# A change to a kernel

A Trainium2 kernel in raw Bass. Each change is traced through the code before it is run; then its result is given, and at the end why.

## The inputs

From the reference program:

~~~python
kernel_name = 'mk_adaln_d1_jaxref_r4_66eb12'
_drawn_inputs = setup_inputs
def setup_inputs(seed: int=0):
    np.random.seed(seed)
    _w = jnp.asarray
    def _L0_attn_setup():
        import jax, jax.numpy as jnp
        import numpy as np
        D_MODEL = 256
        N_HEADS = 16
        TOP_FACTOR = 5
        key = jax.random.key(seed)
        ks = jax.random.split(key, 9)
        B, L, D = (2, 1024, D_MODEL)
        s = 0.02
        return {'x': jax.random.normal(ks[0], (B, L, D), dtype=jnp.float32), 'Wq': jax.random.normal(ks[1], (D, D), dtype=jnp.float32) * s, 'bq': jnp.zeros((D,), dtype=jnp.float32), 'Wk': jax.random.normal(ks[2], (D, D), dtype=jnp.float32) * s, 'bk': jnp.zeros((D,), dtype=jnp.float32), 'Wv': jax.random.normal(ks[3], (D, D), dtype=jnp.float32) * s, 'bv': jnp.zeros((D,), dtype=jnp.float32), 'Wo': jax.random.normal(ks[4], (D, D), dtype=jnp.float32) * s, 'bo': jnp.zeros((D,), dtype=jnp.float32)}
    _L0_attn_in = _L0_attn_setup()
    def _L0_ffn_setup():
        import jax, jax.numpy as jnp
        import numpy as np
        H, F, E, TOPK = (256, 1024, 8, 2)
        B, S = (4, 256)
        key = jax.random.key(seed)
        ks = jax.random.split(key, 7)
        s_h = 1.0 / np.sqrt(H)
        s_f = 1.0 / np.sqrt(F)
        return {'x': jax.random.normal(ks[0], (B, S, H), dtype=jnp.float32), 'router_w': jax.random.uniform(ks[1], (H, E), jnp.float32, -s_h, s_h), 'router_b': jax.random.uniform(ks[2], (E,), jnp.float32, -s_h, s_h), 'w1': jax.random.uniform(ks[3], (E, H, F), jnp.float32, -s_h, s_h), 'b1': jax.random.uniform(ks[4], (E, F), jnp.float32, -s_h, s_h), 'w2': jax.random.uniform(ks[5], (E, F, H), jnp.float32, -s_f, s_f), 'b2': jax.random.uniform(ks[6], (E, H), jnp.float32, -s_f, s_f)}
    _L0_ffn_in = _L0_ffn_setup()
    _L0_c = _w((lambda *s: np.random.randn(*s).astype(np.float32) * 0.05)(2, 256))
    _L0_wmod = _w((lambda *s: np.random.randn(*s).astype(np.float32) * 0.05)(256, 6 * 256) * 256 ** (-0.5))
    _d = {'L0_attn_x': _L0_attn_in['x'], 'L0_attn_Wq': _L0_attn_in['Wq'], 'L0_attn_bq': _L0_attn_in['bq'], 'L0_attn_Wk': _L0_attn_in['Wk'], 'L0_attn_bk': _L0_attn_in['bk'], 'L0_attn_Wv': _L0_attn_in['Wv'], 'L0_attn_bv': _L0_attn_in['bv'], 'L0_attn_Wo': _L0_attn_in['Wo'], 'L0_attn_bo': _L0_attn_in['bo'], 'L0_ffn_router_w': _L0_ffn_in['router_w'], 'L0_ffn_router_b': _L0_ffn_in['router_b'], 'L0_ffn_w1': _L0_ffn_in['w1'], 'L0_ffn_b1': _L0_ffn_in['b1'], 'L0_ffn_w2': _L0_ffn_in['w2'], 'L0_ffn_b2': _L0_ffn_in['b2'], 'L0_c': _L0_c, 'L0_wmod': _L0_wmod}
    _x0 = _d['L0_attn_x']
    _d['L0_attn_x'] = jax.random.normal(jax.random.fold_in(jax.random.key(seed), 1), (2, 2048, 256), dtype=_x0.dtype)
    del _x0
    return _d
def setup_inputs(seed=0):
    import zlib
    import numpy as np
    out = dict(_drawn_inputs(seed))
    spreads = {'L0_attn_bq': (0.0, 0.8),
     'L0_attn_bk': (0.0, 2.0),
     'L0_attn_bv': (0.0, 0.8),
     'L0_attn_bo': (0.0, 0.321)}
    factors = {'L0_attn_Wq': 8.0,
     'L0_attn_Wk': 8.0,
     'L0_attn_Wv': 8.0,
     'L0_attn_Wo': 8.0,
     'L0_ffn_router_b': 6.604,
     'L0_ffn_b1': 26.458,
     'L0_ffn_b2': 8.0}
    for name, (base, spread) in spreads.items():
        noise = np.random.default_rng([zlib.crc32(name.encode()), seed]).standard_normal(out[name].shape)
        drawn = base * np.exp(spread * noise) if base else spread * noise
        out[name] = jnp.asarray(drawn.astype(out[name].dtype))
    for name, factor in factors.items():
        out[name] = (out[name] * factor).astype(out[name].dtype)
    return out
~~~

## The kernel

This version passes the check below. Parts that the changes do not touch are left out, as marked.

~~~python
from contextlib import ExitStack
import concourse.bass as bass
from concourse import mybir
F32 = mybir.dt.float32
BF16 = mybir.dt.bfloat16
F16 = mybir.dt.float16
I32 = mybir.dt.int32
U32 = mybir.dt.uint32
ALU = mybir.AluOpType
ACT = mybir.ActivationFunctionType
AX = mybir.AxisListType.X
P = 128
B, L, D = 2, 2048, 256
# ... lines 14 to 16 left out
TPB = L // P
NT = B * TPB
KD = D // P
TOP = L // 5
TOPE = TOP + TOP % 2
QT = -(-TOP // P)
# ... lines 23 to 28 left out
PARTS = 3
# ... lines 30 to 34 left out
E, F, TOPK = 8, 1024, 2
# ... lines 36 to 43 left out
TILES = WHOLE + UNITS // SUB
COLS = TILES * SUB
SPLIT = UNITS // SUB
ROWS = B * L
HW = D + TOPK
WSCALE = 256.0
def wait(eng, sem, value):
    if isinstance(value, int) and value <= 0:
        return
    eng.wait_ge(sem, value)
# ... lines 54 to 58 left out
    def sem(name):
        sems.append(nc.alloc_semaphore(f"{block}_{name}"))
        return sems[-1]
# ... lines 62 to 65 left out
def pipeline(eng, stages, trips=NT):
    lag = len(stages) - 1
    def step(q, c):
        for s, stage in enumerate(stages):
# ... lines 70 to 73 left out
    head = (lag + 6) // 4
# ... lines 75 to 80 left out
    for c in range(lag):
# ... lines 82 to 86 left out
def raw_of(io, i):
    e, c = divmod(i, PIECES)
# ... lines 89 to 93 left out
def weight_part(cst, i, part):
    e, c = divmod(i, PIECES)
    if c < 2:
        return cst["w1"][:, e, c, part, :]
    return cst["w2"][:, e, (c - 2) * FB // 2:(c - 1) * FB // 2, part, :]
class Chain:
    def __init__(self, eng, sem, base=0):
        self.eng, self.sem, self.base, self.n = eng, sem, base, 0
# ... lines 102 to 105 left out
def setup_block(nc, ctx, io, cst):
    with ExitStack() as own:
        sb, ps, sem = places(nc, own, "setup")
# ... lines 109 to 113 left out
        wt = sb("wt", [P, KD, 3 * D], F32)
        sat = sb("sat", [P, KD, B], F32)
        ca1 = sb("ca1", [P, KD, B], F32)
        satb = sb("satb", [P, KD, B, P], F32)
        bias = sb("bias", [P, 2 * D], F32)
        bkt = sb("bkt", [P, KD], F32)
        p_w = [ps(f"p_w{i}", [P, 512], F32) for i in range(3)]
        p_s = ps("p_s", [P, 2, KD, B], F32)
        p_bias = [ps(f"p_bias{b}", [P, 512], F32) for b in range(B)]
        p_bk = ps("p_bk", [P, KD, B], F32)
        c_here, scale_here, bias_here = sem("c_here"), sem("scale_here"), sem("bias_here")
# ... lines 125 to 130 stand in the diff
        wv = io["wmod"].rearrange("(k p) n -> p k n", p=P)
        with nc.Block() as block:
            @block.sync
            def _(sp):
# ... lines 135 to 143 left out
            def _(act):
                for i, w in enumerate(("Wq", "Wv", "Wk")):
                    act.dma_start(wnat[:, i, :, :], io[w].rearrange("(m p) i -> p m i", p=P)).then_inc(w_here[i], 16)
                for i, b in enumerate(("bq", "bv")):
                    act.dma_start(bias[:, i * D:(i + 1) * D], io[b].rearrange("(a n) -> a n", a=1).broadcast_to([P, D])).then_inc(bias_here, 16)
                with nc.allow_non_contiguous_dma(reason="256 elements of the bias of K"):
                    act.dma_start(bkt[:, :], io["bk"].rearrange("(k p) -> p k", p=P)).then_inc(bias_here, 16)
                act.wait_ge(c_here, 16 * KD)
                act.activation(c_exp[:, :], c_in[:, :], ACT.Exp, scale=-1.0).then_inc(exp_done, 1)
# ... lines 153 to 158 stand in the diff
                step = Chain(pool, g_step)
                pool.memset(cst["eps"][:, :], EPS).then_inc(const_done, 1)
                step(pool.memset(cst["ident"][:, :], 0.0))
                pool.affine_select(out=cst["ident"][:, :], in_=cst["ident"][:, :], compare_op=ALU.not_equal, fill=1.0,
# ... lines 163 to 175 left out
            def _(pe):
                pe.wait_ge(const_done, 3)
                for i in range(3):
# ... lines 179 to 183 left out
                    if i == 0:
                        pe.wait_ge(scale_here, 16)
                        pe.wait_ge(silu_done, 1)
                        for s in range(2):
                            for m in range(KD):
                                for k in range(KD):
                                    last = pe.matmul(p_s[:, s, m, :], wmod[:, k, s * D + m * P:s * D + (m + 1) * P], silu[:, k * B:(k + 1) * B], start=(k == 0), stop=(k == KD - 1))
                        last.then_inc(s_ps, 1)
                pe.wait_ge(satb_done, 1)
                pe.wait_ge(wt_done, 2)
                for b in range(B):
                    for k in range(KD):
                        last = pe.matmul(p_bias[b][:, :], satb[:, k, b, :], wt[:, k, 0:2 * D], start=(k == 0), stop=(k == KD - 1))
                    last.then_inc(bias_ps, 1)
                pe.wait_ge(wt_done, 3)
                for oc in range(KD):
                    for k in range(KD):
                        last = pe.matmul(p_bk[:, oc, :], wt[:, k, 2 * D + oc * P:2 * D + (oc + 1) * P], sat[:, k, :], start=(k == 0), stop=(k == KD - 1))
                last.then_inc(bk_ps, 1)
            @block.vector
            def _(dve):
                step = Chain(dve, v_step)
                dve.wait_ge(exp_done, 1)
                step(dve.tensor_scalar(c_den[:, :], c_exp[:, :], 1.0, None, ALU.add))
                step(dve.reciprocal(c_exp[:, :], c_den[:, :]))
                dve.tensor_tensor(silu[:, :], c_in[:, :], c_exp[:, :], ALU.mult).then_inc(silu_done, 1)
# ... lines 210 to 224 stand in the diff
                    dve.tensor_tensor(cst["biasb"][:, b, :], p_bias[b][:, :], bias[:, :], ALU.add)
                dve.wait_ge(bk_ps, 1)
                dve.tensor_tensor(cst["bkb"][:, :, :], p_bk[:, :, :], bkt[:, :].unsqueeze(2).broadcast_to([P, KD, B]), ALU.add)
def project_block(nc, ctx, io, cst):
    with ExitStack() as own:
        sb, ps, sem = places(nc, own, "project")
        R, BLK = 4, 4
        NB = NT // BLK
        st = sb("st", [P, BLK, 6], F32)
        mv = [sb(f"mv{i}", [P, BLK, 2], F32) for i in range(2)]
# ... lines 235 to 241 stand in the diff
        sq = [sb(f"sq{i}", [P, D], F32) for i in range(2)]
        yk = [sb(f"yk{i}", [P, 512], F32) for i in range(KD)]
        krest = [sb(f"krest{i}", [P, 512], F32) for i in range(KD)]
        k3 = [[sb(f"k3{i}{oc}", [P, PARTS, 512], BF16) for oc in range(KD)] for i in range(2)]
        sgn = sb("sgn", [P, B, D], F32)
        mag = sb("mag", [P, B, D], F32)
        p_h = [ps(f"p_h{i}", [P, 512], F32) for i in range(2)]
        p_qv = [ps(f"p_qv{i}", [P, 2 * D], F32) for i in range(2)]
        p_k = [ps(f"p_k{i}", [P, 512], F32) for i in range(KD)]
# ... lines 251 to 257 stand in the diff
            sem("k_ps"), sem("yk_done"), sem("kpart0_done"), sem("krest_done"), sem("kpart1_done"), sem("kpart2_done"))
        q_saved, k_saved = cst["q_saved"], cst["k_saved"]
        last_y, last_first, last_rest, last_second, last_third = (
            [sem(f"last_y{oc}") for oc in range(KD)], [sem(f"last_first{oc}") for oc in range(KD)], sem("last_rest"), sem("last_second"), sem("last_third"))
        x, mod, wtb, biasb, bkb = cst["x"], cst["mod"], cst["wtb"], cst["biasb"], cst["bkb"]
        q3v = io["q3_d"][0:B * L * H, :].rearrange("(t p h) w -> t p (h w)", p=P, h=H)
        def unrolled(stages):
            for step in range(NT + len(stages) - 1):
                for s, stage in enumerate(stages):
                    if stage is not None and 0 <= step - s < NT:
                        stage(step - s)
        def last_of_block(stage):
            return lambda t: stage(t // BLK) if t % BLK == BLK - 1 else None
        def save_parts(eng, j, oc):
            b, l0 = divmod(j * 512, L)
            n0 = b * H + oc * (P // HD)
            for r in range(PARTS):
                eng.dma_start(io["k3_d"][n0:n0 + P // HD, r, :, l0:l0 + 512], k3[j % 2][oc][:, r, :]).then_inc(k_saved[j % 2], 16)
        with nc.Block() as block:
            @block.sync
            def _(sp):
# ... lines 279 to 281 left out
                def save_k(j):
                    if j == NB - 1:
# ... lines 284 to 286 left out
                    for oc in range(KD):
                        sp.wait_ge(kpart2_done, KD * j + oc + 1)
                        save_parts(sp, j, oc)
                unrolled([None, None, None, None, None, None, None, None, save_q, None, None, last_of_block(save_k)])
            @block.vector
            def _(dve):
                def stats(j):
                    dve.wait_ge(cst["x_here"][j], 16)
                    for i in range(BLK):
                        last = dve.bn_stats(st[:, i, :], x[:, BLK * j + i, :])
                    last.then_inc(st_done, 1)
                    dve.wait_ge(st_done, j + 1)
                    for i in range(BLK):
                        last = dve.bn_aggr(mv[j % 2][:, i, :], st[:, i, :])
# ... lines 301 to 323 stand in the diff
                row = lambda j: mod[:, :, j * D:(j + 1) * D]
                FIX = 5
                def modulation(t):
# ... lines 327 to 329 left out
                    for at, j in ((FIX + 1, 0), (FIX + 5, 3)):
                        if t == at:
                            wait(dve, fixed, 1 if j else 0)
                            dve.tensor_scalar(sgn[:, :, :], row(j), 0.0, 2.0, ALU.is_ge, ALU.mult).then_inc(signs, 1)
                        if t == at + 1:
                            dve.scalar_tensor_tensor(out=mag[:, :, :], in0=row(j), scalar=-1.0, in1=row(j), op0=ALU.mult, op1=ALU.max).then_inc(sizes, 1)
                        if t == at + 2:
                            dve.wait_ge(signs, 1 + (j > 0))
                            dve.tensor_scalar(sgn[:, :, :], sgn[:, :, :], -1.0, None, ALU.add).then_inc(centred, 1)
                        if t == at + 3:
                            dve.wait_ge(sizes, 1 + (j > 0))
                            dve.wait_ge(centred, 1 + (j > 0))
# ... lines 342 to 354 stand in the diff
                        dve.wait_ge(last_first[oc], 1)
                        dve.tensor_tensor(krest[oc][:, :], yk[oc][:, :], k3[(NB - 1) % 2][oc][:, 0, :], ALU.subtract).then_inc(last_rest, 1)
                    for oc in range(KD):
                        dve.wait_ge(last_second, oc + 1)
                        dve.tensor_tensor(k3[(NB - 1) % 2][oc][:, 2, :], krest[oc][:, :], k3[(NB - 1) % 2][oc][:, 1, :], ALU.subtract).then_inc(last_third, 1)
                last_keys()
            @block.gpsimd
            def _(pool):
                def heads(a):
                    return a[:, :].rearrange("p (h d) -> p h d", h=H)
                def second(t):
                    pool.wait_ge(part0_done, t + 1)
                    wait(pool, part2_done, t - R + 1)
                    pool.tensor_tensor(heads(rest[t % R]), heads(y[t % R]), q3[t % 8][:, :, 1, :], ALU.subtract).then_inc(rest_done, 1)
                def third(t):
                    pool.wait_ge(part1_done, t + 1)
                    pool.tensor_tensor(q3[t % 8][:, :, 3, :], heads(rest[t % R]), q3[t % 8][:, :, 2, :], ALU.subtract).then_inc(part2_done, 1)
                def second_k(j):
                    for oc in range(KD if j < NB - 1 else 0):
                        pool.wait_ge(yk_done, KD * j + oc + 1)
                        pool.wait_ge(kpart0_done, KD * j + oc + 1)
                        wait(pool, kpart2_done, KD * (j - 1) + oc + 1)
                        pool.tensor_tensor(krest[oc][:, :], yk[oc][:, :], k3[j % 2][oc][:, 0, :], ALU.subtract).then_inc(krest_done, 1)
                def third_k(j):
                    for oc in range(KD if j < NB - 1 else 0):
                        pool.wait_ge(kpart1_done, KD * j + oc + 1)
                        pool.tensor_tensor(k3[j % 2][oc][:, 2, :], krest[oc][:, :], k3[j % 2][oc][:, 1, :], ALU.subtract).then_inc(kpart2_done, 1)
                unrolled([None, None, None, None, None, second, third, last_of_block(second_k), None, last_of_block(third_k)])
            @block.scalar
            def _(act):
                def deviation(j):
# ... lines 386 to 396 stand in the diff
                    act.wait_ge(y_done, t + 1)
                    wait(act, q_saved[t % 8], 16 * (t // 8))
                    act.activation(q3[t % 8][:, :, 0:2, :], y[t % R][:, :].rearrange("p (h d) -> p h d", h=H).unsqueeze(2).broadcast_to([P, H, 2, HD]), ACT.Copy).then_inc(part0_done, 1)
                    wait(act, norm_done, t - 1)
                    act.activation(sq[t % 2][:, :], y[t % R][:, :], ACT.Square).then_inc(sq_done, 1)
                def second(t):
                    act.wait_ge(rest_done, t + 1)
                    act.activation(q3[t % 8][:, :, 2, :], rest[t % R][:, :].rearrange("p (h d) -> p h d", h=H), ACT.Copy).then_inc(part1_done, 1)
                def first_k(j):
                    b = j * BLK // TPB
# ... lines 407 to 422 stand in the diff
                            act.wait_ge(last_rest, oc + 1)
                            act.activation(k3[j % 2][oc][:, 1, :], krest[oc][:, :], ACT.Copy).then_inc(last_second, 1)
                        act.wait_ge(last_third, KD)
                        save_parts(act, j, 1)
                        return
                    for oc in range(KD):
                        act.wait_ge(krest_done, KD * j + oc + 1)
                        act.activation(k3[j % 2][oc][:, 1, :], krest[oc][:, :], ACT.Copy).then_inc(kpart1_done, 1)
                deviation(0)
# ... lines 432 to 461 stand in the diff
                    b, c = divmod(i, 2)
                    wait(pe, mod_done, i - 1)
                    for k in range(KD):
                        last = pe.matmul(p_mod[i % 2][:, :], cst["silub"][:, k * B + b, :], cst["wmod"][:, k, (c + 1) * 512:(c + 2) * 512], start=(k == 0), stop=(k == KD - 1))
                    last.then_inc(mod_ps, 1)
                unrolled([None, turn_h, None, project, last_of_block(project_k)])
def select_block(nc, ctx, io, cst):
    with ExitStack() as own:
        sb, ps, sem = places(nc, own, "select")
# ... lines 471 to 483 left out
        cnt = sb("cnt", [P, 3], F16)
        tot = sb("tot", [P, 4], F32)
        room = sb("room", [P, 1], F32)
        same, before = cst["same"], cst["before"]
# ... lines 488 to 492 left out
        ramp = sb("ramp", [P, TPB * GH, SLOT_L], F16)
        token = sb("token", [P, TPB], F16)
# ... lines 495 to 513 left out
        WR = 4
        wraw = [half2[:, 2 * (WR + i) * WCH:2 * (WR + i + 1) * WCH].bitcast(F32) for i in range(WR)]
        w_here, whi_done, scaled_done, wlo_done = [sem(f"w_here{i}") for i in range(WR)], sem("whi_done"), sem("scaled_done"), sem("wlo_done")
        WFIRST, WLAST = 0, E * PIECES // 2
        W, CLEARS = D, 8
        attn = io["attn_d"][0:B * L * H, :].rearrange("r d -> (r d)").rearrange("(c p a w) -> c p a w", c=CLEARS, p=P, w=W)
        with nc.Block() as block:
            @block.sync
            def _(sp):
                for c in range(CLEARS):
                    sp.dma_start(attn[c], cst["zero"][:, 0:W].unsqueeze(1).broadcast_to([P, NT // CLEARS, W])).then_inc(cleared, 16)
                for i in range(8):
                    sp.wait_ge(cst["q_saved"][i], 16 * NT // 8)
                for i in range(2):
                    sp.wait_ge(cst["k_saved"][i], 16 * KD * PARTS * (NT // 4) // 2)
# ... lines 529 to 543 left out
            def _(pool):
# ... lines 545 to 563 left out
                for i in range(WFIRST, WLAST):
                    pool.wait_ge(scaled_done, i - WFIRST + 1)
                    pool.tensor_tensor(weight_part(cst, i, 1), raw_tile(wraw[i % WR], i), weight_part(cst, i, 0), ALU.subtract).then_inc(wlo_done, 1)
            @block.scalar
            def _(act):
                for i in range(WFIRST, WLAST):
                    act.wait_ge(w_here[i % WR], 16 * ((i - WFIRST) // WR + 1))
                    act.activation(weight_part(cst, i, 0), raw_tile(wraw[i % WR], i), ACT.Copy, scale=WSCALE).then_inc(whi_done, 1)
                    act.wait_ge(whi_done, i - WFIRST + 1)
                    act.activation(raw_tile(wraw[i % WR], i), raw_tile(wraw[i % WR], i), ACT.Copy, scale=WSCALE).then_inc(scaled_done, 1)
                act.wait_ge(lanes_ready, 1)
                for g in range(GN):
                    act.activation(lane1[:, g, :, :, :], lanef[:, :, g * GH:(g + 1) * GH].unsqueeze(3).broadcast_to([P, TPB, GH, SLOT_L]), ACT.Copy).then_inc(spread_done, 1)
# ... lines 577 to 677 left out
def attend_block(nc, ctx, io, cst):
    with ExitStack() as own:
        sb, ps, sem = places(nc, own, "attend")
# ... lines 681 to 731 left out
        with nc.Block() as block:
            @block.sync
            def _(sp):
                def load_k(n, u):
                    wait(sp, b_ps, TPB * (n - U + 1))
                    rows = io["k3_d"][bass.ds(n, 1)].rearrange("a r d l -> (a r d) l")
                    for at, count in STACK_K:
                        sp.dma_start(kt[u][at * HD:(at + count) * HD, :], rows[0:count * HD, :]).then_inc(k_here[u], 16)
                steps(sp, load_k)
            @block.gpsimd
            def _(pool):
# ... lines 743 to 760 left out
                def turn(n, at):
                    wait(pool, a_done, min(NA * (n + 1) + TURNS[at], NA * N))
# ... lines 763 to 853 left out
            def _(act):
                def queries(n, u):
                    act.wait_ge(q_ps, n + 1)
                    wait(act, b_ps, TPB * (n - U + 1))
                    act.activation(qt[u][0:KR, 0:TOP], q_bank[0:KR, 0:TOP], ACT.Copy).then_inc(q_done, 1)
                def max_rows(n, u):
                    act.wait_ge(mrow_ps, n + 1)
                    act.activation(qt[u][KR:KR + 2, 0:TOP], p_mb[KR:KR + 2, 0:TOP], ACT.Copy).then_inc(mrow_done, 1)
                def probability(n, j):
                    act.wait_ge(b_ps, TPB * n + j + 1)
                    wait(act, pv_ps, GRP * (n - 1) + j // GRP + 1)
                    act.activation(prob[:, j, :], tile_bank(j)[:, 0:TOP], ACT.Exp, scale=SCALE).then_inc(prob_done, 1)
                def products(n):
                    act.wait_ge(pv_ps, GRP * (n + 1))
                    wait(act, out_ps, n)
                    act.activation(pvs[:, :], p_o[:, 0:TOP], ACT.Copy).then_inc(pvs_done, 1)
# ... lines 870 to 998 left out
def route_block(nc, ctx, io, cst):
    with ExitStack() as own:
# ... lines 1001 to 1010 left out
        sb, ps, sem = places(nc, tiles, "route")
# ... lines 1012 to 1017 left out
        at = [sb(f"at{i}", [P, D], F32) for i in range(2)]
# ... lines 1019 to 1022 left out
        mv = [sb(f"mv2{i}", [P, 2], F32) for i in range(4)]
        sd = [sb(f"sd2{i}", [P, 1], F32) for i in range(2)]
        rstd = [sb(f"rstd2{i}", [P, 1], F32) for i in range(2)]
        p_t = [ps(f"p_t{i}", [P, 512], F32) for i in range(2)]
        p_y = [ps(f"p_y{i}", [P, 512], F32) for i in range(2)]
        p_h = [ps(f"p_h{i}", [P, 512], F32) for i in range(2)]
# ... lines 1029 to 1038 left out
        whi_done, wlo_done = [sem(f"whi_done{i}") for i in range(2)], [sem(f"wlo_done{i}") for i in range(2)]
        w_here = [sem(f"w_here{i}") for i in range(2)]
        WFIRST = E * PIECES // 4
# ... lines 1042 to 1047 left out
        def part_of(t, c, part):
            at = bass.ds(WFIRST + t // 4, 1)
# ... lines 1050 to 1053 left out
        wt_ps, wt_done, res_step, norm_step = sem("wt_ps"), sem("wt_done"), sem("res_step"), sem("norm_step")
# ... lines 1055 to 1059 left out
        with nc.Block() as block:
            @block.sync
            def _(sp):
                LATE = 8
                def load(t, c):
# ... lines 1065 to 1070 left out
                    if c % 2:
                        wait(sp, wlo_done[c // 2], t // 4)
                        at = bass.ds(WFIRST + t // 4, 1)
# ... lines 1074 to 1140 left out
            def _(pool):
# ... lines 1142 to 1157 left out
                def scatter_last(c):
                    n, g = N - 1, GN - 1
                    rows, at = (cst["otail"][:, g, :], cst["tidx"][:, g:g + 1]) if c == QT - 1 else (cst["outs"][n % 2][:, c, :], cst["idx"][:, n, c:c + 1])
                    pool.indirect_dma_start(out=io["attn_d"], out_offset=bass.IndirectOffsetOnAxis(ap=at, axis=0), in_=rows, in_offset=None).then_inc(scattered, 16)
                def bias(t, c):
# ... lines 1163 to 1175 left out
            def _(dve):
# ... lines 1177 to 1191 left out
                def low_part(t, c):
                    if c % 2:
                        dve.wait_ge(whi_done[c // 2], t // 4 + 1)
                        dve.scalar_tensor_tensor(out=part_of(t, c, 1), in0=piece(c), scalar=WSCALE, in1=part_of(t, c, 0),
                                                 op0=ALU.mult, op1=ALU.subtract).then_inc(wlo_done[c // 2], 1)
                def normal(t, c):
# ... lines 1198 to 1201 left out
                    dve.tensor_scalar(xn[c % 2][:, :], x2[c][:, :], mv[c][:, 0:1], rstd[c % 2][:, 0:1], ALU.subtract, ALU.mult).then_inc(xn_done, 1)
# ... lines 1203 to 1207 left out
        with ExitStack() as mine:
# ... lines 1209 to 1234 left out
            whole, first, wends, limit = (sb(x_, [P, E], F32) for x_ in ("whole", "first", "wends", "limit"))
# ... lines 1236 to 1250 left out
            with nc.Block() as block:
# ... lines 1252 to 1258 left out
                def _(act):
# ... lines 1260 to 1262 left out
                    for g in range(GROUPS):
                        if g >= SPREAD:
                            act.activation(col1[:, g, :, :], flat(colf)[:, g * GE:(g + 1) * GE].unsqueeze(2).broadcast_to([P, GE, COLS]), ACT.Copy).then_inc(col_spread, 1)
                        act.activation(lane1[:, g, :, :], flat(lanef)[:, g * GE:(g + 1) * GE].unsqueeze(2).broadcast_to([P, GE, P]), ACT.Copy).then_inc(lane_spread, 1)
                @block.tensor
                def _(pe):
# ... lines 1269 to 1271 left out
                    pe.matmul(pm[:, NT * E:2 * NT * E], full[:, :], hot, start=True, stop=True).then_inc(rank_ps, 1)
# ... lines 1273 to 1283 left out
                def _(dve):
# ... lines 1285 to 1297 left out
                    dve.tensor_tensor(dl[:, :], m[1][:, :], m[0][:, :], ALU.subtract).then_inc(dl_done, 1)
# ... lines 1299 to 1389 left out
def expert_block(nc, ctx, io, cst):
    with ExitStack() as own:
        sb, ps, sem = places(nc, own, "expert")
# ... lines 1393 to 1408 left out
        x_ps, xhi_done, xlo_done, h_ps, relu_done, hhi_done, hlo_done, y_ps, y_done = (
            sem("x_ps"), sem("xhi_done"), sem("xlo_done"), sem("h_ps"), sem("relu_done"), sem("hhi_done"), sem("hlo_done"), sem("y_ps"), sem("y_done"))
# ... lines 1411 to 1420 left out
        def steps(eng, body):
            first, last = SPLIT + 1, TILES - 2
# ... lines 1423 to 1437 left out
        with nc.Block() as block:
            @block.sync
            def _(sp):
                def fetch(j):
                    e = [expert_of(sp, j, True, s) for s in range(SUB)]
                    for g in range(G):
                        if not isinstance(j, int) or j > 0:
                            sp.wait_ge(h_ps, G * (j - 1) + g + 1)
# ... lines 1446 to 1454 left out
            def _(pool):
# ... lines 1456 to 1463 left out
                def scatter(j, u, split):
                    wait(pool, y_saved[1 - u], 16 * SUB * ((j + u) // 2))
                    for s in range(SUB):
                        pool.wait_ge(y_done, SUB * j + (s + 1 if split or isinstance(j, int) and j == TILES - 1 else SUB))
# ... lines 1468 to 1482 left out
            def _(pe):
# ... lines 1484 to 1491 left out
                def hidden(j, u, g, e, split):
# ... lines 1493 to 1511 left out
                    last.then_inc(h_ps, 1)
                def output(j, u, g, e, split):
                    s, half = divmod(g, 2)
                    if half == 0:
                        wait(pe, y_done, SUB * j + s - SUB + 1)
# ... lines 1517 to 1549 left out
            def _(act):
                def high(j, u):
                    act.wait_ge(x_ps, j + 1)
                    wait(act, h_ps, G * (j - 1))
                    act.activation(xhi[u][:, :, :], p_x[:, :, :], ACT.Copy).then_inc(xhi_done, 1)
                def body(j, u, split, was_split):
                    e = [expert_of(act, j, split, s) for s in range(SUB if split else 1)]
                    width = P if split else MT
                    for g in range(G):
                        act.wait_ge(h_ps, G * j + g + 1)
# ... lines 1560 to 1569 left out
                def late(j, s):
                    wait(act, gbr_done, SUB * (j - 1) + s + 1)
                    act.activation(gbp[s][:, :], gb(1), ACT.Copy, scale=cst["batch"][:, 1, bass.ds(SUB * j + s, 1)]).then_inc(gbp_done, 1)
# ... lines 1573 to 1577 left out
            def _(dve):
                def finish(j, u, s, split):
# ... lines 1580 to 1585 left out
                    dve.scalar_tensor_tensor(out=ys[u][:, s, :], in0=p_2[s][:, 0:D], scalar=1.0 / WSCALE, in1=b2, op0=ALU.mult, op1=ALU.add).then_inc(low_done if split else sum_done, 1)
                    if split:
                        dve.wait_ge(low_done, SUB * j + s + 1)
                        dve.scalar_tensor_tensor(out=ys[u][:, s, :], in0=p_2[s][:, D:2 * D], scalar=1.0 / WSCALE, in1=ys[u][:, s, :], op0=ALU.mult, op1=ALU.add).then_inc(sum_done, 1)
                    dve.wait_ge(gbp_done, SUB * j + s + 1)
                    wait(dve, y_done, SUB * (j - 1) + s + 1)
# ... lines 1592 to 1594 left out
                    dve.scalar_tensor_tensor(out=ys[u][:, s, :], in0=ys[u][:, s, :], scalar=gate[u][:, s:s + 1], in1=gbr[s][:, :], op0=ALU.mult, op1=ALU.mult).then_inc(y_done, 1)
# ... lines 1596 to 1598 left out
                def low(j, u):
                    dve.wait_ge(xhi_done, j + 1)
                    dve.tensor_tensor(xlo[u][:, :, :], p_x[:, :, :], xhi[u][:, :, :], ALU.subtract).then_inc(xlo_done, 1)
                def gates(j, u):
# ... lines 1603 to 1605 left out
                    wait(dve, y_done, SUB * (j - 1))
                    dve.tensor_reduce(gate[u][:, :], both[u][:, :, :], AX, ALU.add).then_inc(gate_done, 1)
                def body(j, u, split, was_split):
                    if has(j + 2):
                        rows_of(j + 2, u)
                    for g in range(G):
# ... lines 1612 to 1615 left out
                        dve.tensor_tensor(hlo[u][:, 2 * g:2 * g + 2, :], hr[g % 2][:, :, :], hhi[u][:, 2 * g:2 * g + 2, :], ALU.subtract).then_inc(hlo_done, 1)
                        if g == 1 and has(j + 1):
                            low(j + 1, 1 - u)
# ... lines 1619 to 1624 left out
                low(0, 0)
# ... lines 1626 to 1629 left out
def build_program(nc, io):
    with ExitStack() as ctx:
        sb = lambda name, shape, dt: ctx.enter_context(nc.sbuf_tensor(name, shape, dt))[:]
# ... lines 1633 to 1636 left out
        cst = dict(ident=sb("ident", [P, P], F32), identb=sb("identb", [P, P], BF16), eps=sb("eps", [P, 1], F32))
        cst.update(mod=sb("mod", [P, B, 4 * D], F32), idx=sb("idx", [P, N, QT - 1], U32), tidx=sb("tidx", [P, N // 4], U32))
        with ExitStack() as att:
            persist = lambda name, shape: ctx.enter_context(nc.sbuf_tensor(name, shape, F32))
            cst.update(outs=[persist(f"outs{i}", [P, QT - 1, HD]) for i in range(2)], otail=persist("otail", [P, N // 4, HD]))
            with ExitStack() as pre:
                right = lambda name, shape, dt: pre.enter_context(nc.sbuf_tensor(name, shape, dt, side="right"))[:]
                cst.update(v=att.enter_context(nc.sbuf_tensor("v", [P, TPB, B, D], F32, side="right"))[:])
                cst.update(same=right("same", [P, P], F16), before=right("before", [P, P], F16))
                _, _, kept = places(nc, pre, "kept")
                cst.update(q_saved=[kept(f"q_saved{i}") for i in range(8)], k_saved=[kept(f"k_saved{i}") for i in range(2)])
                cst.update(nrm=right("nrm", [P, TPB, B, H], F32), zero=right("zero", [P, B * L * D // (P * NT)], F32))
                with ExitStack() as early:
                    sb = lambda name, shape, dt: early.enter_context(nc.sbuf_tensor(name, shape, dt))[:]
# ... lines 1651 to 1657 stand in the diff
                cst.update(w1=sb("w1", [P, E, KD, 2, F], F16), w2=sb("w2", [P, E, FB, 2, D], F16), wo=sb("wo", [P, KD, D], F32), bo=sb("bo", [P, D], F32),
                           rw=sb("rw", [P, KD, E], F32), rb=sb("rb", [P, E], F32), b1n=sb("b1n", [E * FB, P], F32), b2=sb("b2", [P, E, D], F32))
                select_block(nc, ctx, io, cst)
            attend_block(nc, ctx, io, cst)
        sb = lambda name, shape, dt: ctx.enter_context(nc.sbuf_tensor(name, shape, dt))[:]
        cst.update(b1t=sb("b1t", [P, E * FB], F32),
                   take=sb("take", [P, COLS], U32), drop=sb("drop", [P, COLS], U32), pick=sb("pick", [P, COLS, TOPK], F32), batch=sb("batch", [P, B, COLS], F32), expert=sb("expert", [P, JOBS], I32))
# ... lines 1665 to 1684 left out
~~~

## The check

Each version is built for the chip and then run in the instruction-level simulator with its race detector on. The run must end, and the outputs must be finite and agree with the reference within bounds. A version can fail by a data race, a semaphore race, a deadlock, NaN or inf, wrong values, a read of memory that it has not written, or a refusal by the build. The simulator fills memory that was never written with NaN and refuses most reads of bytes that still belong to an earlier tile.

## Change 1, to the kernel above

~~~diff
--- before.py
+++ after.py
@@ -125,6 +125,7 @@
         w_here = [sem(f"w_here{i}") for i in range(3)]
         exp_done, silu_done, const_done, g_step, v_step = sem("exp_done"), sem("silu_done"), sem("const_done"), sem("g_step"), sem("v_step")
         s_ps, s_done, satb_done, wt_ps, wt_done, wtb_done = sem("s_ps"), sem("s_done"), sem("satb_done"), sem("wt_ps"), sem("wt_done"), sem("wtb_done")
+        whi_done = sem("whi_done")
         bias_ps, bk_ps, bias_done = sem("bias_ps"), sem("bk_ps"), sem("bias_done")
         wmod, x = cst["wmod"], cst["x"]
         xv = io["x"].rearrange("b (t p) d -> p (b t) d", p=P)
@@ -153,6 +154,10 @@
                 for i in range(3):
                     act.wait_ge(wt_ps, i + 1)
                     act.activation(wt[:, :, i * D:(i + 1) * D], p_w[i][:, :].rearrange("p (k n) -> p k n", k=KD), ACT.Copy).then_inc(wt_done, 1)
+                    act.wait_ge(s_done, 2)
+                    for b in range(B):
+                        for k in range(KD):
+                            act.activation(cst["wtb"][:, b, k, 0, i * D:(i + 1) * D], wt[:, k, i * D:(i + 1) * D], ACT.Copy, scale=ca1[:, k, b:b + 1]).then_inc(whi_done, 1)
             @block.gpsimd
             def _(pool):
                 pool.memset(cst["zero"][:, :], 0.0)
@@ -210,15 +215,16 @@
                 dve.wait_ge(silu_done, 1)
                 dve.tensor_copy(cst["silub"][:, :, :], silu[:, :].unsqueeze(2).broadcast_to([P, KD * B, P]))
                 dve.wait_ge(s_ps, 1)
-                dve.tensor_scalar(ca1[:, :, :], p_s[:, 1, :, :], 1.0, None, ALU.add).then_inc(s_done, 1)
+                dve.tensor_scalar(ca1[:, :, :], p_s[:, 1, :, :], 1.0, WSCALE, ALU.add, ALU.mult).then_inc(s_done, 1)
                 dve.tensor_copy(sat[:, :, :], p_s[:, 0, :, :]).then_inc(s_done, 1)
                 dve.wait_ge(s_done, 2)
                 dve.tensor_copy(satb[:, :, :, :], sat[:, :, :].unsqueeze(3).broadcast_to([P, KD, B, P])).then_inc(satb_done, 1)
                 for i in range(3):
-                    dve.wait_ge(wt_done, i + 1)
                     for b in range(B):
                         for k in range(KD):
-                            dve.tensor_scalar(cst["wtb"][:, b, k, i * D:(i + 1) * D], wt[:, k, i * D:(i + 1) * D], ca1[:, k, b:b + 1], None, ALU.mult)
+                            dve.wait_ge(whi_done, (i * B + b) * KD + k + 1)
+                            dve.scalar_tensor_tensor(out=cst["wtb"][:, b, k, 1, i * D:(i + 1) * D], in0=wt[:, k, i * D:(i + 1) * D], scalar=ca1[:, k, b:b + 1],
+                                                     in1=cst["wtb"][:, b, k, 0, i * D:(i + 1) * D], op0=ALU.mult, op1=ALU.subtract)
                 dve.wait_ge(bias_here, 48)
                 for b in range(B):
                     dve.wait_ge(bias_ps, b + 1)
@@ -235,7 +241,9 @@
         sd = [sb(f"sd{i}", [P, BLK], F32) for i in range(2)]
         rstd = [sb(f"rstd{i}", [P, BLK], F32) for i in range(2)]
         h = [sb(f"h{i}", [P, D], F32) for i in range(R)]
-        ht = [sb(f"ht{i}", [P, KD, BLK, P], F32) for i in range(2)]
+        hthi = [sb(f"hthi{i}", [P, KD, BLK, P], F16) for i in range(2)]
+        htlo = [sb(f"htlo{i}", [P, KD, BLK, P], F16) for i in range(2)]
+        shift = [sb(f"shift{i}", [P, BLK], F32) for i in range(2)]
         y = [sb(f"y{i}", [P, D], F32) for i in range(R)]
         rest = [sb(f"rest{i}", [P, D], F32) for i in range(R)]
         q3 = [sb(f"q3{i}", [P, H, HELD, HD], BF16) for i in range(8)]
@@ -251,7 +259,8 @@
         p_mod = [ps(f"p_mod{i}", [P, 512], F32) for i in range(2)]
         st_done, mv_done, sd_done, rstd_done = sem("st_done"), sem("mv_done"), sem("sd_done"), sem("rstd_done")
         mod_ps, mod_done, signs, sizes, centred, fixed = sem("mod_ps"), sem("mod_done"), sem("signs"), sem("sizes"), sem("centred"), sem("fixed")
-        h_done, h_ps, ht_done = sem("h_done"), sem("h_ps"), sem("ht_done")
+        h_done, h_ps, hthi_done, htlo_done = [sem(f"h_done{i}") for i in range(2)], sem("h_ps"), sem("hthi_done"), sem("htlo_done")
+        shift_done = sem("shift_done")
         qv_ps, y_done, v_done, part0_done, sq_done = sem("qv_ps"), sem("y_done"), sem("v_done"), sem("part0_done"), sem("sq_done")
         rest_done, part1_done, part2_done, norm_done = sem("rest_done"), sem("part1_done"), sem("part2_done"), sem("norm_done")
         k_ps, yk_done, kpart0_done, krest_done, kpart1_done, kpart2_done = (
@@ -301,23 +310,32 @@
                     last.then_inc(mv_done, 1)
                 def invert(j):
                     dve.wait_ge(sd_done, j + 1)
+                    for i in (1, 3):
+                        wait(dve, h_done[1], BLK // 2 * (j - 2) + (i + 1) // 2)
                     dve.reciprocal(rstd[j % 2][:, :], sd[j % 2][:, :]).then_inc(rstd_done, 1)
+                    dve.wait_ge(rstd_done, j + 1)
+                    dve.scalar_tensor_tensor(out=shift[j % 2][:, :], in0=mv[j % 2][:, :, 0], scalar=-1.0, in1=rstd[j % 2][:, :], op0=ALU.mult, op1=ALU.mult).then_inc(shift_done, 1)
                 def norm(t):
                     j, i = divmod(t, BLK)
-                    wait(dve, h_ps, t - R + 1)
-                    dve.wait_ge(rstd_done, j + 1)
-                    dve.tensor_scalar(h[t % R][:, :], x[:, t, :], mv[j % 2][:, i, 0:1], rstd[j % 2][:, i:i + 1], ALU.subtract, ALU.mult).then_inc(h_done, 1)
+                    if t % 2 == 0:
+                        wait(dve, h_ps, t - R + 1)
+                        dve.wait_ge(shift_done, j + 1)
+                        dve.tensor_scalar(h[t % R][:, :], x[:, t, :], rstd[j % 2][:, i:i + 1], shift[j % 2][:, i:i + 1], ALU.mult, ALU.add).then_inc(h_done[0], 1)
                     if i == 1 and j + 1 < NB:
                         stats(j + 1)
                     if i == 3 and j + 1 < NB:
                         invert(j + 1)
+                def low(t):
+                    dve.wait_ge(hthi_done, t + 1)
+                    at = lambda a: a[t // BLK % 2][:, :, t % BLK, :]
+                    dve.tensor_tensor(at(htlo), p_h[t % 2][:, 0:D].rearrange("p (k n) -> p k n", k=KD), at(hthi), ALU.subtract).then_inc(htlo_done, 1)
                 def evacuate(t):
                     dve.wait_ge(qv_ps, t + 1)
                     wait(dve, sq_done, t - R + 1)
                     wait(dve, rest_done, t - R + 1)
                     b = t // TPB
-                    dve.tensor_tensor(y[t % R][:, :], p_qv[t % 2][:, 0:D], biasb[:, b, 0:D], ALU.add).then_inc(y_done, 1)
-                    dve.tensor_tensor(cst["v"][:, t % TPB, b, :], p_qv[t % 2][:, D:2 * D], biasb[:, b, D:2 * D], ALU.add).then_inc(v_done, 1)
+                    dve.scalar_tensor_tensor(out=y[t % R][:, :], in0=p_qv[t % 2][:, 0:D], scalar=1.0 / WSCALE, in1=biasb[:, b, 0:D], op0=ALU.mult, op1=ALU.add).then_inc(y_done, 1)
+                    dve.scalar_tensor_tensor(out=cst["v"][:, t % TPB, b, :], in0=p_qv[t % 2][:, D:2 * D], scalar=1.0 / WSCALE, in1=biasb[:, b, D:2 * D], op0=ALU.mult, op1=ALU.add).then_inc(v_done, 1)
                 def squares(t):
                     dve.wait_ge(sq_done, t + 1)
                     dve.tensor_reduce(cst["nrm"][:, t % TPB, t // TPB, :], sq[t % 2][:, :].rearrange("p (h d) -> p h d", h=H), AX, ALU.add).then_inc(norm_done, 1)
@@ -342,13 +360,16 @@
                             dve.scalar_tensor_tensor(out=row(j), in0=mag[:, :, :], scalar=0.25, in1=sgn[:, :, :], op0=ALU.max, op1=ALU.mult).then_inc(fixed, 1)
                 stats(0)
                 invert(0)
-                unrolled([norm, None, None, None, evacuate, squares, modulation])
+                for step in range(NT + 6):
+                    for lag, stage in ((0, norm), (4, evacuate), (2, low), (5, squares), (6, modulation)):
+                        if 0 <= step - lag < NT:
+                            stage(step - lag)
                 def last_keys():
                     dve.wait_ge(k_ps, KD * NB)
                     dve.wait_ge(krest_done, KD * (NB - 1))
-                    dve.tensor_scalar(yk[1][:, :], p_k[1][:, :], bkb[:, 1, B - 1:B], None, ALU.add).then_inc(last_y[1], 1)
+                    dve.tensor_scalar(yk[1][:, :], p_k[1][:, :], 1.0 / WSCALE, bkb[:, 1, B - 1:B], ALU.mult, ALU.add).then_inc(last_y[1], 1)
                     dve.wait_ge(k_saved[(NB - 1) % 2], 16 * KD * PARTS * ((NB - 1) // 2))
-                    dve.tensor_scalar(k3[(NB - 1) % 2][1][:, 0, :], p_k[1][:, :], bkb[:, 1, B - 1:B], None, ALU.add).then_inc(last_first[1], 1)
+                    dve.tensor_scalar(k3[(NB - 1) % 2][1][:, 0, :], p_k[1][:, :], 1.0 / WSCALE, bkb[:, 1, B - 1:B], ALU.mult, ALU.add).then_inc(last_first[1], 1)
                     dve.wait_ge(kpart2_done, KD * (NB - 1))
                     for oc in range(KD):
                         dve.wait_ge(last_y[oc], 1)
@@ -386,11 +407,17 @@
                     act.wait_ge(mv_done, j + 1)
                     wait(act, rstd_done, j - 1)
                     act.activation(sd[j % 2][:, :], mv[j % 2][:, :, 1], ACT.Sqrt, bias=cst["eps"][:, 0:1]).then_inc(sd_done, 1)
+                def norm(t):
+                    j, i = divmod(t, BLK)
+                    if t % 2:
+                        wait(act, h_ps, t - R + 1)
+                        act.wait_ge(shift_done, j + 1)
+                        act.activation(h[t % R][:, :], x[:, t, :], ACT.Identity, scale=rstd[j % 2][:, i:i + 1], bias=shift[j % 2][:, i:i + 1]).then_inc(h_done[1], 1)
                 def copy_ht(t):
                     act.wait_ge(h_ps, t + 1)
                     wait(act, qv_ps, t - 2 * BLK + 1)
                     wait(act, k_ps, KD * (t // BLK - 1))
-                    act.activation(ht[t // BLK % 2][:, :, t % BLK, :], p_h[t % 2][:, 0:D].rearrange("p (k n) -> p k n", k=KD), ACT.Copy).then_inc(ht_done, 1)
+                    act.activation(hthi[t // BLK % 2][:, :, t % BLK, :], p_h[t % 2][:, 0:D].rearrange("p (k n) -> p k n", k=KD), ACT.Copy).then_inc(hthi_done, 1)
                     if t % BLK == 0 and t // BLK + 1 < NB:
                         deviation(t // BLK + 1)
                 def first(t):
@@ -407,16 +434,16 @@
                     if j == NB - 1:
                         act.wait_ge(k_ps, KD * j + 1)
                         act.wait_ge(krest_done, KD * (j - 1) + 1)
-                        act.activation(yk[0][:, :], p_k[0][:, :], ACT.Identity, bias=bkb[:, 0, b:b + 1]).then_inc(last_y[0], 1)
+                        act.activation(yk[0][:, :], p_k[0][:, :], ACT.Identity, bias=bkb[:, 0, b:b + 1], scale=1.0 / WSCALE).then_inc(last_y[0], 1)
                         act.wait_ge(k_saved[j % 2], 16 * KD * PARTS * (j // 2))
-                        act.activation(k3[j % 2][0][:, 0, :], p_k[0][:, :], ACT.Identity, bias=bkb[:, 0, b:b + 1]).then_inc(last_first[0], 1)
+                        act.activation(k3[j % 2][0][:, 0, :], p_k[0][:, :], ACT.Identity, bias=bkb[:, 0, b:b + 1], scale=1.0 / WSCALE).then_inc(last_first[0], 1)
                         return
                     for oc in range(KD):
                         act.wait_ge(k_ps, KD * j + oc + 1)
                         wait(act, krest_done, KD * (j - 1) + oc + 1)
-                        act.activation(yk[oc][:, :], p_k[oc][:, :], ACT.Identity, bias=bkb[:, oc, b:b + 1]).then_inc(yk_done, 1)
+                        act.activation(yk[oc][:, :], p_k[oc][:, :], ACT.Identity, bias=bkb[:, oc, b:b + 1], scale=1.0 / WSCALE).then_inc(yk_done, 1)
                         wait(act, k_saved[j % 2], 16 * KD * PARTS * (j // 2))
-                        act.activation(k3[j % 2][oc][:, 0, :], p_k[oc][:, :], ACT.Identity, bias=bkb[:, oc, b:b + 1]).then_inc(kpart0_done, 1)
+                        act.activation(k3[j % 2][oc][:, 0, :], p_k[oc][:, :], ACT.Identity, bias=bkb[:, oc, b:b + 1], scale=1.0 / WSCALE).then_inc(kpart0_done, 1)
                 def second_k(j):
                     if j == NB - 1:
                         for oc in range(KD):
@@ -432,30 +459,33 @@
                 for i in range(4):
                     act.wait_ge(mod_ps, i + 1)
                     act.activation(mod[:, i // 2, (i % 2) * 512:(i % 2 + 1) * 512], p_mod[i % 2][:, :], ACT.Copy).then_inc(mod_done, 1)
-                unrolled([None, None, copy_ht, None, first, second, last_of_block(first_k), None, last_of_block(second_k)])
+                unrolled([norm, None, copy_ht, None, first, second, last_of_block(first_k), None, last_of_block(second_k)])
             @block.tensor
             def _(pe):
                 def turn_h(t):
-                    pe.wait_ge(h_done, t + 1)
-                    wait(pe, ht_done, t - 1)
+                    pe.wait_ge(h_done[t % 2], t // 2 + 1)
+                    wait(pe, htlo_done, t - 1)
                     for k in range(KD):
                         last = pe.transpose(p_h[t % 2][:, k * P:(k + 1) * P], h[t % R][:, k * P:(k + 1) * P], cst["ident"][:, :])
                     last.then_inc(h_ps, 1)
                 def project(t):
-                    pe.wait_ge(ht_done, t + 1)
+                    pe.wait_ge(htlo_done, t + 1)
                     wait(pe, y_done, t - 1)
                     wait(pe, v_done, t - 1)
-                    for k in range(KD):
-                        last = pe.matmul(p_qv[t % 2][:, :], ht[t // BLK % 2][:, k, t % BLK, :], wtb[:, t // TPB, k, 0:2 * D], start=(k == 0), stop=(k == KD - 1))
+                    for n, (hp, part) in enumerate(((hthi, 0), (hthi, 1), (htlo, 0))):
+                        for k in range(KD):
+                            last = pe.matmul(p_qv[t % 2][:, :], hp[t // BLK % 2][:, k, t % BLK, :], wtb[:, t // TPB, k, part, 0:2 * D],
+                                             start=(n == 0 and k == 0), stop=(n == 2 and k == KD - 1))
                     last.then_inc(qv_ps, 1)
                 def project_k(j):
                     b = j * BLK // TPB
                     for oc in range(KD):
                         wait(pe, kpart0_done, KD * (j - 1) + oc + 1)
                         wait(pe, yk_done, KD * (j - 1) + oc + 1)
-                        for k in range(KD):
-                            last = pe.matmul(p_k[oc][:, :], wtb[:, b, k, 2 * D + oc * P:2 * D + (oc + 1) * P], ht[j % 2][:, k, :, :].rearrange("p t n -> p (t n)"),
-                                             start=(k == 0), stop=(k == KD - 1))
+                        for n, (hp, part) in enumerate(((hthi, 0), (hthi, 1), (htlo, 0))):
+                            for k in range(KD):
+                                last = pe.matmul(p_k[oc][:, :], wtb[:, b, k, part, 2 * D + oc * P:2 * D + (oc + 1) * P], hp[j % 2][:, k, :, :].rearrange("p t n -> p (t n)"),
+                                                 start=(n == 0 and k == 0), stop=(n == 2 and k == KD - 1))
                         last.then_inc(k_ps, 1)
                 pe.wait_ge(cst["rows_here"], 16)
                 for i in range(4):
@@ -1651,7 +1681,7 @@
                     _, _, sem = places(nc, early, "load")
                     cst.update(x_here=[sem(f"x_here{i}") for i in range(NT // 4)], rows_here=sem("rows_here"))
                     cst.update(wmod=sb("wmod", [P, KD, 6 * D], F32), silub=sb("silub", [P, KD * B, P], F32), x=sb("x", [P, NT, D], F32),
-                               wtb=sb("wtb", [P, B, KD, 3 * D], F32), biasb=sb("biasb", [P, B, 2 * D], F32), bkb=sb("bkb", [P, KD, B], F32))
+                               wtb=sb("wtb", [P, B, KD, 2, 3 * D], F16), biasb=sb("biasb", [P, B, 2 * D], F32), bkb=sb("bkb", [P, KD, B], F32))
                     setup_block(nc, ctx, io, cst)
                     project_block(nc, ctx, io, cst)
                 sb = lambda name, shape, dt: ctx.enter_context(nc.sbuf_tensor(name, shape, dt))[:]
~~~

### Trace

1. The diff, hunk by hunk.
- Setup semaphores: a new `whi_done`.
- Setup scalar: after each copy of `p_w[i]` into `wt`, a wait on `s_done`, then four activations from `wt` into part 0 of `wtb`, scaled by `ca1`.
- Setup vector: `ca1` gains `WSCALE`. The `wt_done` wait goes, and part 1 of `wtb` is the residual.
- Project tiles: `ht` becomes `hthi` and `htlo` in F16, and `shift` is new.
- Project semaphores: `h_done` becomes a pair, `ht_done` becomes `hthi_done` and `htlo_done`, and `shift_done` is new.
- Project vector: `invert`, `norm`, `low`, `evacuate`, the step order and `last_keys` change.
- Project scalar: `norm` for odd tiles, `copy_ht` into `hthi`, and 1/WSCALE in `first_k`.
- Project tensor: three products instead of one, and new waits.
- `wtb` is reshaped to [P, B, KD, 2, 3*D] in F16.

2. Space. `wtb` was 2*2*768*4 = 12288 bytes and is now 2*2*2*768*2 = 12288. `ht` held 4096 bytes per buffer, and `hthi` plus `htlo` hold 2048 + 2048. `shift` adds 32 bytes in all. There is no meaningful growth.

3. Setup scalar, deadlock. Does `act.wait_ge(s_done, 2)` at i=0 close a cycle? `s_done` needs `s_ps`, which PE signals in its i=0 trip after `silu_done` and `scale_here`. `silu_done` needs `exp_done`, which ACT issued before this loop. PE's three `p_w` tiles are separate and the printed PE lines before `s_ps` wait on nothing from this loop (lines 179 to 183 are left out). No cycle appears in the printed lines.

4. Setup scalar, read after write. `act.activation(wt[:, :, i * D:(i + 1) * D], ...).then_inc(wt_done, 1)` writes `wt`, and the next ACT instruction, with b=0, k=0, reads `wt[:, 0, i * D:(i + 1) * D]`. What orders the two?
The only wait between them is `act.wait_ge(s_done, 2)`. Both `s_done` increments come from DVE, on `ca1` and `sat`, through `p_s`, `wmod` and `silu`. That chain never passes through `wt_done`.
At i=0 the wait might take long enough by accident. At i=1 `s_done` is already 2, so it passes at once: the copy fills columns 256 to 511 of both k rows, and the next instruction reads row 0 of those bytes. i=2 repeats this on 512 to 767.
Could issue order on ACT suffice? The Trainium skill calls the ScalarE queue strict FIFO, but its VectorE page reports that a same-engine read after write without a semaphore reads stale data, and names a ScalarE accumulator output used as the next operation's `scale` as another measured case. FIFO issue is therefore not a completion order.
The kernel's own lines treat ACT likewise: the select block places `act.wait_ge(whi_done, i - WFIRST + 1)` between two ACT instructions on one raw tile. DVE here has `dve.wait_ge(s_done, 2)` before its own `sat` is read. No `act.wait_ge(wt_done, i + 1)` stands in this loop. The accesses are unordered.

5. Setup vector. `whi_done` counts 1 to 12 in i, b, k order, and the wait is (i*2+b)*2+k+1: 1 at the start, 7 at i=1, b=1, k=0, and 12 at the end. Part 0 is therefore finished before it is subtracted. The removed `wt_done` wait leaves DVE's read of `wt` resting on the increment of an ACT instruction issued after the copy. `ca1` is covered by DVE's own `s_done` wait.

6. Scale. `ca1` carries 256, and it is used only for `wtb`. The biases use `sat` and `satb` with plain `wt`. `evacuate`, `first_k` and `last_keys` all multiply by 1/256 before adding the bias. With weights of deviation about 0.16, the scaled values are near 41, within F16. The values agree.

7. `shift` and `rstd`. `invert(j)` waits for `rstd_done` j+1 before reading `rstd`, and `norm` on both engines waits for `shift_done` j+1. Shift is -mean*rstd, so x*rstd+shift matches the former formula. For reuse, invert(2) waits for `h_done[1]` at 1 and 2, the two odd tiles of block 0; invert(7) waits for 11 and 12, the odd tiles through block 5. ACT's reads are therefore finished. ACT's reads of `x` follow `x_here` through DVE's stats and `shift_done`.

8. `h_done`. Even tiles count on DVE and odd tiles on ACT. PE waits for t//2+1: t=0 takes 1 of the first, t=1 takes 1 of the second, t=31 takes 16. Each semaphore has one incrementing engine. Slot reuse is covered by `h_ps` at t-3.

9. `hthi` and `htlo`. `copy_ht(t)` waits for `qv_ps` t-7 and `k_ps` 2*(t//4-1), which free both halves. `low(t)` waits for `hthi_done` t+1, so it inherits those waits. `turn_h(t)` waits for `htlo_done` t-1, meaning `low(t-2)` has read the same `p_h` bank, and ACT read it before that. Bank accesses are ordered.

10. Step order. DVE runs norm(s), evacuate(s-4), low(s-2). At s=10, evacuate(6) needs project(6), which needs low(6) from s=8, already issued. PE reaches it after turn_h(8), which needs norm(8) and low(6). At s=11, invert(3) needs deviation(3), which ACT issues at step 10 with copy_ht(8), and `h_done[1]` at 4, meaning tile 7 at ACT step 7. ACT norm(13) then needs `shift_done` 4 from DVE step 11. Every dependency points to an earlier step.

11. Operands. The products pair F16 with F16 into 512-column F32 banks, one accumulation group of six matmuls, start only on the first and stop on the last. DVE's three-operand forms read one PSUM tensor each. These are legal.

12. Weighing. The project block's new accesses trace cleanly. The fault met first is in setup: ACT reads `wt` right after writing it with only an unrelated `s_done` wait between. It is unordered on every schedule at i=1 and i=2. With the race detector on, a report of a data race on `wt` in the setup block is expected, before any output comparison.

Verdict before the run: it fails with a data race (chance of passing: 6 in 100).

### Result

The version failed with a data race.

~~~text
RaceCondition: Single-core race (core 0)
READ(setup_wt) without proper synchronization with prior op WRITE(setup_wt) which is Activation instruction #8, but this READ is only synchronized with Activation instructions through #7.
Prior Instruction I-75 : ACT Activation wait:S[setup_wt_ps]>=1 out=[dt.float32@setup_wt_set:[[1536, 128], [768, 2], [1, 256]]] in=[dt.float32@setup_p_w0_set:[[512, 128], [1, 512]], 0, 1, 0] func=ActivationFunctionType.Copy  update:S[setup_wt_done]++1
Current Instruction I-77 : ACT Activation wait:S[setup_s_done]>=2 out=[dt.float16@wtb_set:[[6144, 128], [1, 256]]] in=[dt.float32@setup_wt_set:[[1536, 128], [1, 256]], 0, dt.float32@setup_ca1_set:[[4, 128], [1, 1]], 0] func=ActivationFunctionType.Copy  update:S[setup_whi_done]++1
~~~

## Trying a fix

Step 4 of the trace found this fault: I-75 is the copy from p_w0 into wt, I-77 the first scaled read of it, held only by setup_s_done. A repair can supply a wait on setup_wt_done at i + 1.

~~~diff
--- before.py
+++ after.py
@@ -155,4 +155,5 @@
                     act.wait_ge(wt_ps, i + 1)
                     act.activation(wt[:, :, i * D:(i + 1) * D], p_w[i][:, :].rearrange("p (k n) -> p k n", k=KD), ACT.Copy).then_inc(wt_done, 1)
+                    act.wait_ge(wt_done, i + 1)
                     act.wait_ge(s_done, 2)
                     for b in range(B):
~~~

The copy increments wt_done on completion, so ACT reads wt only after trip i's copy has landed; the count i + 1 matches one increment per trip. DVE reaches wt through whi_done, which now follows that wait. The new wait depends on nothing but the preceding copy, so it adds no cycle. What remains is a second fault in the project block, hidden until now, or in lines left out; steps 7 to 10 found none there. Chance of passing: 82 in 100.

The patched version passed the check.

The run confirms that the wait on `wt_done` at `i + 1` cures the race in the simulator, and that no fault hidden behind it fails the check; the patched version was not run on a chip. The wait holds each trip's first scaled copy until the copy into `wt` has completed, giving up any overlap of those two ACT instructions. The change is otherwise kept whole.

## Why change 1 failed

The deciding rule is the checker's: a read must be synchronized with the write it follows, on the same engine too. Before the change only DVE and PE read `wt`, behind `dve.wait_ge(wt_done, i + 1)`, `pe.wait_ge(wt_done, 2)` and `pe.wait_ge(wt_done, 3)`.

For the chip this is unclear. The Trainium skill's ScalarE page says back-to-back ACTIVATEs overlap by about 93 ns, but the stale reads of step 4 are not this pair of plain copies.

The trace in hindsight. The verdict was right, and step 4 decided it. The message reports the trip i=0, which that step thought might be late enough by accident.

Step 10 says "Every dependency points to an earlier step". That is false. `low(8)` at DVE step 10 waits for `hthi_done` 9, which `copy_ht(8)` signals at ACT step 10, and `first(6)` waits for `y_done` from `evacuate(6)` in the same step. No cycle follows. Step 11 says that DVE's three-operand forms read one PSUM tensor each; the one that writes `shift` and the residual of `wtb` in setup read none, which is legal too.

Step 3 leaned on left-out PE lines; the pass of the patched version settles its deadlock question in the simulator, and the check found no fault there in the values, the order or the legality that steps 6 to 11 examine.

To carry over. When a change makes an engine read a tile it has itself just written, check that a wait or an explicit drain between the two covers that write: a wait on its own semaphore, on the increment of a later compute instruction of that engine, or through a chain that passes through one of these; a wait on a chain that passes through neither, or queue order alone, does not count for the checker.
